# A change to a kernel

A Trainium2 kernel in raw Bass. Each change is traced through the code before it is run; then its result is given, and at the end why.

## The inputs

From the reference program:

~~~python
kernel_name = 'mk_cond_resid_d4_seqx_r8_7f607d'
~~~

The reference program's inputs, by name, type and shape:

~~~text
x: float32 [128, 32, 128]
itok_B_0_2: int32 [128]
itok_Sx32_0_1023: int32 [32, 32]
condB_uprev: float32 [128]
itok_B_0_7: int32 [128]
itok_B_0_15: int32 [128]
mask_SxS_bk0: bool [32, 32]
mask_Sx32_bk1: bool [32, 32]
L0_cond_W1: float32 [128, 32]
L0_cond_b1: float32 [32]
L0_cond_v: float32 [32]
L1_cond_Wq: float32 [128, 128]
L1_cond_bq: float32 [128]
L1_cond_Wk: float32 [128, 128]
L1_cond_bk: float32 [128]
L1_cond_Wv: float32 [128, 128]
L1_cond_bv: float32 [128]
L1_cond_Wo: float32 [128, 128]
L1_cond_bo: float32 [128]
L2_cond_wi: float32 [512, 128]
L2_cond_wo: float32 [128, 512]
L2_cond_common_wi_a: float32 [16, 128]
L2_cond_common_wi_b: float32 [512, 16]
L2_cond_common_wo_a: float32 [16, 512]
L2_cond_common_wo_b: float32 [128, 16]
L2_cond_experts_wi_a: float32 [8, 16, 128]
L2_cond_experts_wi_b: float32 [8, 512, 16]
L2_cond_experts_wo_a: float32 [8, 16, 512]
L2_cond_experts_wo_b: float32 [8, 128, 16]
L3_cond_fc1_w: float32 [512, 128]
L3_cond_fc1_b: float32 [512]
L3_cond_fc2_w: float32 [96, 512]
L3_cond_fc2_b: float32 [96]
L3_cond_experts_w: float32 [16, 32, 512]
L3_cond_experts_b: float32 [16, 32]
~~~

## The kernel

This version passes the check below. Parts that the changes do not touch are left out, as marked.

~~~python
from contextlib import ExitStack
import concourse.bass as bass
from concourse import mybir
F32 = mybir.dt.float32
F32R = mybir.dt.float32r
I32 = mybir.dt.int32
U8 = mybir.dt.uint8
ALU = mybir.AluOpType
ACT = mybir.ActivationFunctionType
AX = mybir.AxisListType
P = 128
B = 128
S = 32
D = 128
Q4 = P // S
G = 4
TOK = G * P
NBLK = B * S // TOK
ROWS = G * Q4
TILES = B // Q4
A0 = 32
TH = 3
H = 16
DH = D // H
HG = 4
H4 = H // HG
F = 512
FC = F // P
RANK = 16
E2 = 8
E3 = 16
PART = 32
SHARED = D - PART
SCALE = DH ** -0.5
NEG = -1e30
LAM_MAX, LAM_RATE, ALPHA = 10.0, 5.0, 2.0
# ... lines 37 to 40 left out
R_IA, R_IB, R_OA, R_OB, R_FB, R_END = 0, D, D + F, D + 2 * F, 2 * D + 2 * F, 3 * D + 2 * F
# ... lines 42 to 44 left out
EARLY = W_END + R_END + I_END
DMA_ROWS = [r for r in range(ROWS) if r % Q4 != Q4 - 1]
def cond_resid_kernel(nc, xt, xn, ints, bools, cols, attn_w, rank_w, ffn_w, fc2t, e3t, out):
    with ExitStack() as ctx:
        def sb(name, shape, dt=F32):
            return ctx.enter_context(nc.sbuf_tensor(name, shape, dt))
        def bank(name):
            return ctx.enter_context(nc.psum_tensor(name, [P, 512], F32))
        def sem(name):
            return ctx.enter_context(nc.semaphore(name))
# ... lines 55 to 71 left out
        def parts(name, shape):
            return sb(name + "_h", shape, F32R), sb(name + "_l", shape, F32R)
        ffn_p = parts("ffn", [P, N_END])
# ... lines 75 to 89 left out
        bias = sb("bias", [P, TILES, S])
# ... lines 91 to 95 left out
        bo_eff = sb("bo_eff", [D, 1])
# ... lines 97 to 100 left out
        l0s = sb("l0s", [P, G, S])
        l0e = sb("l0e", [P, G, S])
        l0m, l0d, l0r = sb("l0m", [P, G]), sb("l0d", [P, G]), sb("l0r", [P, G])
        l0c = sb("l0c", [P, G])
        poolT = sb("poolT", [P, G, S])
        x1T = sb("x1T", [D, TOK])
        bqk = sb("bqk", [P, 2])
        qT = sb("qT", [P, TOK])
        kb = sb("kb", [P, H4, TOK])
        vb = sb("vb", [P, G, H, Q4, DH + 1])
        sc = sb("sc", [P, 2, H, S])
        rmax = sb("rmax", [P, 2, H])
        ex = sb("ex", [P, 2, H, S])
# ... lines 114 to 117 left out
        x2T = sb("x2T", [D, TOK])
        x2p = parts("x2", [D, TOK])
        lowm = sb("lowm", [P, TOK])
        lowp = parts("lowp", [P, TOK])
        outn = lowm[:, :].rearrange("p (g d) -> p g d", g=G)
        x3T = sb("x3T", [D, TOK])
        x3p = parts("x3", [D, TOK])
        x3b = sb("x3b", [D, TOK])
        x3n = sb("x3n", [P, TOK])
        hT = sb("hT", [P, FC, TOK])
        hid = sb("hid", [P, FC, TOK])
        btmp = sb("btmp", [P, TILES, S])
        rw = sb("rw", [P, ROWS, FC, D])
        o_s = sb("o_s", [P, G, D])
        pooled = ctx.enter_context(nc.psum_tensor("pooled", [P, Q4, 512], F32))
        pA0, pA1, pS1, pB1 = (pooled[:, q, :] for q in range(Q4))
        pS0, pV, pB0, pB2 = (bank(n) for n in ("pS0", "pV", "pB0", "pB2"))
        pS = [pS0, pS1]
        GIN = [pS0, pB2, pB1, pS1]
        WOUT = [[pB1, pA0, pB0, pB2], [pB1, pS0, pB0, pB2]]
        ld_cols, ld_ints, ld_bools, ld_scorer, ld_w1 = (
            sem("ld_cols"), sem("ld_ints"), sem("ld_bools"), sem("ld_scorer"), sem("ld_w1"))
        ld_attn, ld_rank, ld_ffn, ld_rw = sem("ld_attn"), sem("ld_rank"), sem("ld_ffn"), sem("ld_rw")
        ld_xT, ld_xN, st_out = sem("ld_xT"), sem("ld_xN"), sem("st_out")
        prep = sem("prep")
        w_high, w_low = sem("w_high"), sem("w_low")
        prep_act, prep_pe, prep_pool = sem("prep_act"), sem("prep_pe"), sem("prep_pool")
        ids_sb = sem("ids_sb")
        tables, vblk_sb, busy_sb = sem("tables"), sem("vblk_sb"), sem("busy_sb")
        h_ps, th_sb, s_ps = sem("h_ps"), sem("th_sb"), sem("s_ps")
        l0_step, l0_exp, pool_ps, x1_sb = (
            sem("l0_step"), sem("l0_exp"), sem("pool_ps"), sem("x1_sb"))
        q_ps, k_ps, v_ps = sem("q_ps"), sem("k_ps"), sem("v_ps")
        bqk_sb, q_sb, k_sb, v_sb = sem("bqk_sb"), sem("q_sb"), sem("k_sb"), sem("v_sb")
        sc_begun, sc_ps, sc_sb, mx_sb = sem("sc_begun"), sem("sc_ps"), sem("sc_sb"), sem("mx_sb")
        sub_sb, ex_sb, pt_sb, pv_ps = sem("sub_sb"), sem("ex_sb"), sem("pt_sb"), sem("pv_ps")
        rc_sb, on_sb, o_sb = sem("rc_sb"), sem("on_sb"), sem("o_sb")
        wo_ps, x2_sb, x2h_sb, x2l_sb = sem("wo_ps"), sem("x2_sb"), sem("x2h_sb"), sem("x2l_sb")
        low_ps, low_sb, lowl_sb = sem("low_ps"), sem("low_sb"), sem("lowl_sb")
        hid_ps, hid_sb, rwo_sb = sem("hid_ps"), sem("hid_sb"), [sem("rwo_sb%d" % g) for g in range(G)]
        aT_ps, aT_sb, bpair_sb, weff_ps, weff_sb = (
            sem("aT_ps"), sem("aT_sb"), sem("bpair_sb"), sem("weff_ps"), sem("weff_sb"))
        out_ps, outn_sb, outT_ps = sem("out_ps"), sem("outn_sb"), sem("outT_ps")
# ... lines 161 to 163 left out
        end_ps, end_sb, row_ps = sem("end_ps"), sem("end_sb"), sem("row_ps")
        rw_sb, fin_ps, res_sb = sem("rw_sb"), sem("fin_ps"), sem("res_sb")
        def at(eng, s, value):
            if isinstance(value, int) and value <= 0:
                return
            eng.wait_ge(s, value)
        N_FFN, N_RW = 2, 1 + FC
        PREP_VEC = [0]
        def bias_steps(first, last):
            n = last - first
            def by_token(x):
                return x[:, :].unsqueeze(1).to_broadcast([P, n, S])
            def by_tile(x):
                return x[:, first:last].unsqueeze(2).to_broadcast([P, n, S])
# ... lines 178 to 183 left out
            def load_xT(i):
                at(sp, x1_sb, i)
                sp.dma_start(xT[:, :], xt[i]).then_inc(ld_xT, 16)
            def load_xN(i):
                at(sp, pool_ps, i)
                sp.dma_start(xN[:, :, :], xn[i]).then_inc(ld_xN, 16)
            def load_x(i):
                load_xT(i)
                load_xN(i)
            def store(i):
                at(sp, res_sb, i + 1)
                sp.dma_start(out[i], o_s[:, :, :]).then_inc(st_out, 16)
# ... lines 196 to 236 left out
            def step(ins):
                ids_made[0] += 1
                ins.then_inc(ids_sb, 1)
                pool.wait_ge(ids_sb, ids_made[0])
            def wrap(col, width, n):
                x, t = intf[:, col:col + width], under[:, 0:width]
                step(pool.tensor_scalar(t, x, 0.0, float(n), ALU.is_lt, ALU.mult))
                step(pool.tensor_tensor(x, x, t, ALU.add))
                step(pool.tensor_scalar(x, x, 0.0, float(n - 1), ALU.max, ALU.min))
# ... lines 246 to 269 left out
            def third_layer_ids():
                wrap(I_E3, B, E3)
                step(pool.tensor_scalar(oh3[:, :], intf[0:E3 + 1, I_E3:I_E3 + B], cols_s[0:E3 + 1, C_E3:C_E3 + 1],
                                        None, ALU.is_equal))
                assert ids_made[0] == IDS_OH3
            def second_layer_ids():
                wrap(I_E2, B, E2)
                step(pool.tensor_copy(e2i[:, :], intf[:, I_E2:I_E2 + B]))
            def later_ids():
                step(pool.tensor_scalar(oh2[:, :], intf[:, I_E2:I_E2 + B], cols_s[:, C_E2:C_E2 + 1], ALPHA,
                                        ALU.is_equal, ALU.mult))
                step(pool.tensor_copy(e3i[:, :], intf[:, I_E3:I_E3 + B]))
                assert ids_made[0] == IDS_END
            def values_home():
                pool.memset(vb[:, :, :, :, :], 0.0).then_inc(prep_pool, 1)
                pool.wait_ge(prep_pool, 1)
                for q in range(Q4):
                    pool.memset(vb[S * q:S * q + S, :, :, q, DH:DH + 1], 1.0).then_inc(prep_pool, 1)
                pool.wait_ge(prep_pool, 1 + Q4)
# ... lines 289 to 294 left out
            def subtract_max(i, g):
                at(pool, mx_sb, G * i + g + 1)
                pool.tensor_tensor(sc[:, g % 2, :, :], sc[:, g % 2, :, :],
                                   rmax[:, g % 2, :].unsqueeze(2).to_broadcast([P, H, S]),
                                   ALU.subtract).then_inc(sub_sb, 1)
# ... lines 300 to 323 left out
            def weight_lows(to, first, width, n):
                at(pool, w_high, n)
                pool.tensor_tensor(ffn_p[1][:, to:to + width], ffn_s[:, first:first + width],
                                   ffn_p[0][:, to:to + width], ALU.subtract).then_inc(w_low, 1)
# ... lines 328 to 343 left out
            def step_of(n):
                at(pool, x3b_sb, n - 1)
                if isinstance(n, int) and n == 1:
                    pool.wait_ge(weff_sb, E2)
                    pool.wait_ge(w_low, 3)
                out_weights(n - 1)
                if isinstance(n, int) and n == 1:
                    pool.wait_ge(ld_rw, 16 * N_RW)
                subtract_max(n, 0)
                subtract_max(n, 1)
                expert_weights(n - 1, 0)
                subtract_max(n, 2)
                expert_weights(n - 1, 1)
                subtract_max(n, 3)
                expert_weights(n - 1, 2)
                expert_weights(n - 1, 3)
                biased_x3(n - 1)
# ... lines 361 to 368 left out
        def _(act):
# ... lines 370 to 372 left out
            act.wait_ge(ld_cols, 16)
            act.activation(lam[:, :], cols_s[:, C_U:C_U + TILES], ACT.Exp, scale=-LAM_RATE).then_inc(prep_act, 1)
            def tanh(i):
                at(act, h_ps, i + 1)
                act.activation(th[:, :], pV[:, 0:P], ACT.Tanh, bias=scorer_s[:, 0:1]).then_inc(th_sb, 1)
            def l0_exps(i):
                at(act, l0_step, L0_STEPS * i + 3)
                act.activation(l0e[:, :, :], l0s[:, :, :], ACT.Exp).then_inc(l0_exp, 1)
            def queries(i):
                at(act, q_ps, i + 1)
                at(act, sc_ps, HG * i)
                act.activation(qT[:, :], pA1[:, :], ACT.Identity, bias=bqk[:, 0:1]).then_inc(q_sb, 1)
            def values(i):
                at(act, v_ps, i + 1)
                for q in range(Q4):
                    part = slice(S * q, S * q + S)
                    act.activation(vb[part, :, :, q, 0:DH].rearrange("p g h d -> p (g h) d"),
                                   pV[part, :].rearrange("p (n d) -> p n d", d=DH), ACT.Copy).then_inc(v_sb, 1)
            def exps(i, g):
                t = G * i + g
                at(act, sub_sb, t + 1)
                at(act, pt_sb, t - 1)
                act.activation(ex[:, g % 2, :, :], sc[:, g % 2, :, :], ACT.Exp).then_inc(ex_sb, 1)
            def relu(i, c):
                at(act, hid_ps, FC * i + c + 1)
                act.activation(hid[:, c, :], [pB1, pB2, pB0, pB1][c][:, :], ACT.Relu).then_inc(hid_sb, 1)
            def gelu(i, c):
                at(act, g_ps, FC * i + c + 1)
                act.activation(hT[:, c, :], GIN[c][:, :], ACT.Gelu,
                               bias=cols_s[:, C_FC1B + c:C_FC1B + c + 1]).then_inc(g_sb, 1)
            def out_rows(i):
                at(act, out_ps, G * (i + 1))
                act.activation(outn[:, :, :].rearrange("p g d -> p (g d)"), pB2[:, :], ACT.Copy).then_inc(outn_sb, 1)
            def out_factor():
                act.wait_ge(aT_ps, 1)
                act.activation(aT[:, :], pA1[:, :], ACT.Copy).then_inc(aT_sb, 1)
            def expert_out(half, j):
                act.wait_ge(weff_ps, Q4 * half + j + 1)
                act.activation(weff[:, 2 * j:2 * j + 2, 2 * half:2 * half + 2, :].rearrange("p k c d -> p c k d"),
                               WOUT[half][j][:, :].rearrange("p (c k d) -> p c k d", c=2, k=2),
                               ACT.Copy).then_inc(weff_sb, 1)
            def x2_high(i):
                at(act, x2_sb, i + 1)
                act.activation(x2p[0][:, :], x2T[:, :], ACT.Copy).then_inc(x2h_sb, 1)
            def table(n, function):
                at(act, tables, 2 * n - (2 if function is ACT.Exp else 1))
                act.activation(spare[:, :], cols_s[:, C_IOTA:C_IOTA + 1], function).then_inc(tables, 1)
            def weight_highs(to, first, width):
                act.activation(ffn_p[0][:, to:to + width], ffn_s[:, first:first + width], ACT.Copy).then_inc(w_high, 1)
            def token_major(i, ps=pB0):
                at(act, x3t_ps, i + 1)
                act.activation(x3n[:, :], ps[:, :], ACT.Copy).then_inc(x3n_sb, 1)
            def next_x():
                act.wait_ge(x1_sb, 1)
                act.dma_start(xT[:, :], xt[1]).then_inc(ld_xT, 16)
                act.wait_ge(pool_ps, 1)
                act.dma_start(xN[:, :, :], xn[1]).then_inc(ld_xN, 16)
# ... lines 430 to 447 left out
            exps(0, 0)
            weight_highs(N_FC1, W_FC1, F)
            exps(0, 1)
            out_factor()
            tanh(1)
            exps(0, 2)
            l0_exps(1)
            expert_out(0, 0)
            expert_out(0, 1)
            exps(0, 3)
            expert_out(0, 2)
            expert_out(0, 3)
            act.wait_ge(prep, P_PRODUCTS)
            weight_highs(N_I, W_I, F)
            expert_out(1, 0)
            expert_out(1, 1)
            expert_out(1, 2)
            expert_out(1, 3)
            x2_high(0)
            def step_of(n, last, next_block=True):
                queries(n)
                table(n, ACT.Exp)
                if next_block:
                    tanh(n + 1)
                if last is not None:
                    token_major(last)
                if next_block:
                    l0_exps(n + 1)
                exps(n, 0)
                values(n)
                exps(n, 1)
                relu(n - 1, 0)
                relu(n - 1, 1)
                exps(n, 2)
                relu(n - 1, 2)
                relu(n - 1, 3)
                exps(n, 3)
                table(n, ACT.Gelu)
                out_rows(n - 1)
                x2_high(n)
                for c in range(FC):
                    gelu(n - 1, c)
# ... lines 490 to 502 left out
        def _(pe):
            mm = pe.matmul
            def keep_busy(n, ps, w):
                for _ in range(n):
                    mm(ps[:, :], w[:, 0:P], w[:, 0:TOK], start=True, stop=True)
# ... lines 508 to 514 left out
            def scorer_out(i):
                at(pe, th_sb, i + 1)
                at(pe, q_sb, i)
                mm(pA1[:, 0:P], vblk[:, :], th[:, :], start=True, stop=True).then_inc(s_ps, 1)
            def pooling(i):
                at(pe, ld_xN, 16 * (i + 1))
                at(pe, l0_step, L0_STEPS * (i + 1))
                at(pe, k_sb, i)
                for g in range(G):
                    for q in range(Q4):
                        k = slice(S * q, S * q + S)
                        last = mm(pooled[:, q, S * g:S * g + S], xN[k, g, :], poolT[k, g, :], start=True, stop=True)
                last.then_inc(pool_ps, 1)
            def project(i, ps, w, done):
                at(pe, x1_sb, i + 1)
                mm(ps[:, :], w[:, :], x1T[:, :], start=True, stop=True).then_inc(done, 1)
            def queries(i):
                project(i, pA1, wq_s, q_ps)
            def keys(i):
                project(i, pA0, wk_s, k_ps)
            def values(i):
                at(pe, th_sb, (1 if i == 0 else min(i + 2, NBLK)) if isinstance(i, int) else i + 2)
                for g in range(G):
                    last = mm(pV[:, P * g:P * g + P], x1T[:, P * g:P * g + P], wv_s[:, :], start=True, stop=True)
                last.then_inc(v_ps, 1)
            def by_head(ps):
                return ps[:, :].rearrange("p (h g t) -> p h g t", h=H4, g=G)
# ... lines 542 to 558 left out
            def weigh(i, hg):
                at(pe, pt_sb, HG * i + hg + 1)
                if hg == 0:
                    at(pe, v_sb, Q4 * (i + 1))
                if hg == 2:
                    at(pe, on_sb, HG * i + 2)
                w = Q4 * (DH + 1)
                for g in range(G):
                    for h4 in range(H4):
                        at_col = (hg % 2) * G * w + g * w
                        last = mm(pV[S * h4:S * h4 + S, at_col:at_col + w], pt[:, hg % 2, G * h4 + g, :],
                                  vb[:, g, H4 * hg + h4, :, :], start=True, stop=True)
                last.then_inc(pv_ps, 1)
            def attn_out(i):
                at(pe, o_sb, i + 1)
                mm(pV[:, :], wo_s[:, :], oT[:, :, :], start=True, stop=True).then_inc(wo_ps, 1)
            def parts3(ps, w, x, start, stop, low=None):
                mm(ps, w[0], x[0], start=start, stop=False)
                mm(ps, w[1], x[0], start=False, stop=False)
                if low is not None:
                    at(pe, *low)
                return mm(ps, w[0], x[1], start=False, stop=stop)
            def weight(first, c=0):
                return [w[:, first + P * c:first + P * c + P] for w in ffn_p]
            def chunk(pair, c):
                return [w[:, c, :] for w in pair]
            def whole(pair):
                return [w[:, :] for w in pair]
            HID = [pB1, pB2, pB0, pB1]
            def low(i):
                at(pe, x2h_sb, i + 1)
                at(pe, x3_sb, 2 * i - 1)
                parts3(pB0[:, :], weight(N_EIA), whole(x2p), True, True, (x2l_sb, i + 1)).then_inc(low_ps, 1)
            def hidden(i, c):
                if c == 1:
                    at(pe, res_sb, i - 1 if isinstance(i, int) and i == NBLK - 1 else i)
                if c == 2:
                    at(pe, x3n_sb, i - 1 if isinstance(i, int) and i == NBLK - 1 else i)
                if c == 3:
                    at(pe, hid_sb, FC * i + 1)
                parts3(HID[c][:, :], weight(N_I, c), whole(x2p), True, False)
            def hidden_expert(i, c):
                at(pe, low_sb, 2 * (i + 1))
                parts3(HID[c][:, :], weight(N_EIB, c), whole(lowp), False, True, (lowl_sb, i + 1)).then_inc(hid_ps, 1)
            def out_rows(i):
                at(pe, hid_sb, FC * (i + 1))
                for g in range(G):
                    at(pe, rwo_sb[g], 16 * len(DMA_ROWS) // G * (i + 1))
                    at(pe, rwp_sb, G * i + g + 1)
                    for c in range(FC):
                        for q in range(Q4):
                            tok = slice(P * g + S * q, P * g + S * q + S)
                            last = mm(pB2[S * q:S * q + S, P * g:P * g + P], hid[:, c, tok],
                                      rwo[:, Q4 * g + q, c, :], start=(c == 0), stop=(c == FC - 1))
                    last.then_inc(out_ps, 1)
            def out_turn(i):
                at(pe, outn_sb, i + 1)
                for g in range(G):
                    last = pe.transpose(pB0[:, P * g:P * g + P], outn[:, g, :], ident[:, :])
                last.then_inc(outT_ps, 1)
            def out_factor():
                pe.wait_ge(ld_ffn, 16 * N_FFN)
                pe.wait_ge(q_sb, 1)
                for c in range(FC):
                    last = pe.transpose(pA1[:, P * c:P * c + P], ffn_s[:, W_EOA + P * c:W_EOA + P * c + P],
                                        ident[:, :])
                last.then_inc(aT_ps, 1)
            def base_out(half, j):
                if half == 0 and j == 0:
                    pe.wait_ge(prep, P_WO)
                if half == 0 and j == 1:
                    pe.wait_ge(k_sb, 1)
                if half == 0 and j == 2:
                    pe.wait_ge(prep, P_PRODUCTS)
                if half == 0 and j == 3:
                    pe.wait_ge(prep, P_FBIAS)
                if half == 1 and j == 1:
                    pe.wait_ge(sc_sb, 3)
                elif half == 1:
                    pe.wait_ge(weff_sb, j + 1)
                first = 2 * half
                base = ffn_s[:, W_O + P * first:W_O + P * first + 2 * P]
                mm(WOUT[half][j][:, :], ident[:, :],
                   base.rearrange("p (c d) -> p c d", c=2).unsqueeze(2).to_broadcast([P, 2, 2, D]),
                   start=True, stop=False)
            def pairs_out(half):
                if half == 0:
                    pe.wait_ge(aT_sb, 1)
                    pe.wait_ge(bpair_sb, 3)
                for c in range(2):
                    for j in range(Q4):
                        k = slice(S * j, S * j + S)
                        first = P * (2 * half + c)
                        last = mm(WOUT[half][j][:, 2 * P * c:2 * P * c + 2 * P], aT[k, first:first + P],
                                  bpair[k, :, :], start=False, stop=(c == 1))
                        if c == 1:
                            last.then_inc(weff_ps, 1)
            def fc1(i):
                at(pe, x3_sb, 2 * (i + 1))
                for c in range(FC - 1):
                    if c == 0:
                        at(pe, sc_sb, G * NBLK if isinstance(i, int) and i == NBLK - 1 else G * (i + 2))
                    if c == 2:
                        at(pe, x1_sb, min(i + 3, NBLK) if isinstance(i, int) else i + 3)
                    high, low_part = weight(N_FC1, c)
                    mm(GIN[c][:, :], high, x3p[0][:, :], start=True, stop=False)
                    mm(GIN[c][:, :], low_part, x3p[0][:, :], start=False, stop=False)
                at(pe, x3l_sb, i + 1)
                for c in range(FC - 1):
                    mm(GIN[c][:, :], weight(N_FC1, c)[0], x3p[1][:, :], start=False, stop=True).then_inc(g_ps, 1)
                parts3(GIN[FC - 1][:, :], weight(N_FC1, FC - 1), whole(x3p), True, True).then_inc(g_ps, 1)
            def token_major(i, ps=pB0):
                at(pe, x3b_sb, i + 1)
                if not (isinstance(i, int) and i >= NBLK - 2):
                    at(pe, low_sb, 2 * (i + 2) - 1)
                for g in range(G):
                    last = pe.transpose(ps[:, P * g:P * g + P], x3b[:, P * g:P * g + P], ident[:, :])
                last.then_inc(x3t_ps, 1)
            def final(i, g, ps=pB2):
                if g == 0:
                    at(pe, rw_sb, ROWS * (i + 1))
                    at(pe, g_sb, FC * (i + 1))
                for c in range(FC):
                    for q in range(Q4):
                        tok = slice(P * g + S * q, P * g + S * q + S)
                        last = mm(ps[S * q:S * q + S, P * g:P * g + P], hT[:, c, tok],
                                  rw[:, Q4 * g + q, c, :], start=(c == 0), stop=(c == FC - 1))
                if ps is not pB2:
                    last.then_inc(row_ps, 1)
                elif g == G - 1:
                    last.then_inc(fin_ps, 1)
            LAST = [pV, pA1, pA0, pS0]
            def final_by_chunk(i):
                at(pe, rw_sb, ROWS * (i + 1))
                at(pe, x3n_sb, i)
                at(pe, res_sb, i)
                for c in range(FC):
                    at(pe, g_sb, FC * i + c + 1)
                    for g in range(G):
                        for q in range(Q4):
                            tok = slice(P * g + S * q, P * g + S * q + S)
                            last = mm(LAST[g][S * q:S * q + S, 0:P], hT[:, c, tok],
                                      rw[:, Q4 * g + q, c, :], start=(c == 0), stop=(c == FC - 1))
                        if c == FC - 1:
                            last.then_inc(end_ps, 1)
            def factor(first, width):
                return rank_s[0:RANK, first:first + width]
            def prepare_wi():
                mm(pB0[:, :], factor(R_IA, D), factor(R_IB, F), start=True, stop=True).then_inc(prep_pe, 1)
            def prepare_wo():
                for c in range(FC):
                    last = mm(pB1[:, P * c:P * c + P], factor(R_OA + P * c, P), factor(R_OB, D), start=True, stop=True)
                last.then_inc(prep_pe, 1)
                mm(pB2[:, 0:1], wo_s[:, :], cols_s[:, C_BV:C_BV + 1], start=True, stop=True).then_inc(prep_pe, 1)
            def prepare_last_bias():
                pe.wait_ge(ids_sb, IDS_OH3)
                mm(pB2[:, P:P + B], rank_s[:, R_FB:R_END], oh3[:, :], start=True, stop=True).then_inc(prep_pe, 1)
            pe.wait_ge(busy_sb, 1)
            keep_busy(9, pS0, x2p[0])
            pe.wait_ge(ld_w1, 16)
            pe.sem_inc(fin_ps, 1)
            scorer_in(0)
            keep_busy(2, pS0, x2p[0])
            pe.wait_ge(vblk_sb, 1 + Q4)
            scorer_out(0)
            keep_busy(14, pS0, x2p[0])
            pooling(0)
            keep_busy(2, pS0, x2p[0])
            pe.wait_ge(ld_attn, 16)
            keys(0)
            queries(0)
            values(0)
            pe.wait_ge(ld_rank, 16)
            pe.wait_ge(ld_cols, 16)
# ... lines 733 to 749 left out
            scorer_out(1)
            base_out(0, 2)
            base_out(0, 3)
            pairs_out(0)
            weigh(0, 1)
            base_out(1, 0)
            base_out(1, 1)
            weigh(0, 2)
            weigh(0, 3)
            base_out(1, 2)
            base_out(1, 3)
            pairs_out(1)
            pe.wait_ge(w_high, 2)
            attn_out(0)
            pe.wait_ge(weff_sb, 5)
            pooling(1)
            pe.wait_ge(weff_sb, 6)
            keep_busy(4, pS0, ffn_p[0])
            def step_of(n, last, next_block=True):
                if last is None:
                    pe.wait_ge(weff_sb, 2 * Q4)
                    pe.wait_ge(w_low, 1)
                low(n - 1)
                queries(n)
                keys(n)
                if last is not None:
                    token_major(last)
                if next_block:
                    scorer_in(n + 1)
                if last is not None:
                    final(last, 0)
                    final(last, 1)
                else:
                    pe.wait_ge(w_low, 3)
                    hidden(n - 1, 0)
                    hidden_expert(n - 1, 0)
                if next_block:
                    scorer_out(n + 1)
                if last is not None:
                    final(last, 2)
                scores(n, 0)
                if last is not None:
                    final(last, 3)
                values(n)
                if last is not None:
                    hidden(n - 1, 0)
                    hidden_expert(n - 1, 0)
                scores(n, 1)
                hidden(n - 1, 1)
                hidden_expert(n - 1, 1)
                weigh(n, 0)
                hidden(n - 1, 2)
                hidden_expert(n - 1, 2)
                weigh(n, 1)
                hidden(n - 1, 3)
                hidden_expert(n - 1, 3)
                weigh(n, 2)
                out_rows(n - 1)
                weigh(n, 3)
                if next_block:
                    pooling(n + 1)
                out_turn(n - 1)
                attn_out(n)
                fc1(n - 1)
            step_of(1, None)
            with pe.Fori(2, NBLK - 1) as n:
                step_of(n, n - 2)
            step_of(NBLK - 1, NBLK - 3, False)
            low(NBLK - 1)
            final(NBLK - 2, 0, pA0)
            final(NBLK - 2, 1, pA0)
            for c in range(FC):
                hidden(NBLK - 1, c)
                hidden_expert(NBLK - 1, c)
            final(NBLK - 2, 2, pA0)
            out_rows(NBLK - 1)
            final(NBLK - 2, 3, pA0)
            out_turn(NBLK - 1)
            token_major(NBLK - 2, pA1)
            keep_busy(2, pS0, ffn_p[0])
            fc1(NBLK - 1)
            token_major(NBLK - 1, pB0)
            final_by_chunk(NBLK - 1)
        @block.vector
        def _(dve):
            tt, ts, stt = dve.tensor_tensor, dve.tensor_scalar, dve.scalar_tensor_tensor
            def step(ins):
                PREP_VEC[0] += 1
                ins.then_inc(prep, 1)
                dve.wait_ge(prep, PREP_VEC[0])
            def prepare_pooling():
                dve.wait_ge(ld_ints, 16)
                step(dve.tensor_copy(intf[:, :], ints_s[:, :]))
                assert PREP_VEC[0] == P_INTS
                step(ts(cnt[:, :], intf[:, I_TYPE:I_TYPE + TILES], 0.0, None, ALU.is_equal))
                step(stt(neg_c[:, :], intf[:, I_TYPE:I_TYPE + TILES], 1.0, cnt[:, :], ALU.is_equal, ALU.subtract))
                dve.wait_ge(ld_cols, 16)
                mask_tokens(0, TILES)
                count_tokens(0, G)
            def mask_tokens(first, last):
                n = last - first
                step(tt(masked[:, first:last, :], cols_s[:, C_SIGN:C_SIGN + S].unsqueeze(1).to_broadcast([P, n, S]),
                        neg_c[:, first:last].unsqueeze(2).to_broadcast([P, n, S]), ALU.is_equal))
            def count_tokens(first, last):
                c = cnt[:, first:last]
                step(dve.tensor_reduce(c, masked[:, first:last, :], AX.X, ALU.add))
                step(ts(c, c, -1.0, float(S), ALU.mult, ALU.add))
            def prepare_hits():
                dve.wait_ge(ids_sb, IDS_IDX)
                step(tt(hits[:, :, :], idxm[:, :].unsqueeze(1).to_broadcast([P, S, S]),
                        cols_s[:, C_IOTA:C_IOTA + S].unsqueeze(2).to_broadcast([P, S, S]), ALU.is_equal))
            def prepare_counts():
                step(dve.tensor_reduce(ntab[:, :], hits[:, :, :], AX.X, ALU.add))
                step(ts(ctab[:, :], ntab[:, :], 1.0, None, ALU.max))
                assert PREP_VEC[0] == P_COUNT
                step(ts(ztab[:, :], ntab[:, :], -0.5, -2 * NEG, ALU.add, ALU.mult))
                step(ts(ntab[:, :], mk[:, 0:S], -1.0, None, ALU.add))
            def prepare_bias():
                dve.wait_ge(prep_act, 2)
                dve.wait_ge(ids_sb, IDS_LAM)
                step(tt(ltab[:, :], ltab[:, :], ztab[:, :], ALU.min))
                for args in bias_steps(0, G):
                    step(tt(*args))
            def later_bias(first, last):
                for args in bias_steps(first, last):
                    step(tt(*args))
            def prepare_product(first, ps, n):
                dve.wait_ge(prep_pe, n)
                dve.wait_ge(ld_ffn, 16 * N_FFN)
                w = ffn_s[:, first:first + F]
                step(stt(w, ps[:, :], ALPHA, w, ALU.mult, ALU.add))
            def prepare_biases():
                dve.wait_ge(prep_pe, 4)
                step(tt(bo_eff[:, :], pB2[:, 0:1], cols_s[:, C_BO:C_BO + 1], ALU.add))
                step(dve.tensor_copy(fbias[:, :], pB2[:, P:P + B]))
                assert PREP_VEC[0] == P_FBIAS
            def pool_weights(i, part):
                n = L0_STEPS * i
                if part == 0:
                    at(dve, s_ps, i + 1)
                    stt(l0s[:, :, :], masked[:, bass.ds(G * i, G), :], NEG,
                        pA1[:, 0:P].rearrange("p (g l) -> p g l", g=G), ALU.mult, ALU.add).then_inc(l0_step, 1)
                    at(dve, l0_step, n + 1)
                    dve.tensor_reduce(l0m[:, :], l0s[:, :, :], AX.X, ALU.max).then_inc(l0_step, 1)
                    at(dve, l0_step, n + 2)
                    tt(l0s[:, :, :], l0s[:, :, :], l0m[:, :].unsqueeze(2).to_broadcast([P, G, S]),
                       ALU.subtract).then_inc(l0_step, 1)
                    return
                at(dve, l0_exp, i + 1)
                dve.tensor_reduce(l0d[:, :], l0e[:, :, :], AX.X, ALU.add).then_inc(l0_step, 1)
                at(dve, l0_step, n + 4)
                tt(l0r[:, :], l0d[:, :], cnt[:, bass.ds(G * i, G)], ALU.mult).then_inc(l0_step, 1)
                at(dve, l0_step, n + 5)
                dve.reciprocal(l0c[:, :], l0r[:, :]).then_inc(l0_step, 1)
                at(dve, l0_step, n + 6)
                tt(l0e[:, :, :], l0e[:, :, :], l0c[:, :].unsqueeze(2).to_broadcast([P, G, S]),
                   ALU.mult).then_inc(l0_step, 1)
                at(dve, l0_step, n + 7)
                dve.transpose(poolT[:, :, :], l0e[:, :, :]).then_inc(l0_step, 1)
            def x1(i):
                at(dve, pool_ps, i + 1)
                at(dve, x2_sb, i)
                by_slot = lambda x: x[:, :].rearrange("p (g q s) -> p q g s", g=G, q=Q4)
                tt(by_slot(x1T), pooled[:, :, 0:P].rearrange("p q (g s) -> p q g s", g=G), by_slot(xT),
                   ALU.add).then_inc(x1_sb, 1)
            def keys(i):
                at(dve, k_ps, i + 1)
                stt(kb[:, :, :], pA0[:, :].unsqueeze(1).to_broadcast([P, H4, TOK]), bqk[:, 1:2],
                    cols_s[:, C_HEAD:C_HEAD + H4].unsqueeze(2).to_broadcast([P, H4, TOK]),
                    ALU.add, ALU.mult).then_inc(k_sb, 1)
            def score_max(i, g):
                t = G * i + g
                at(dve, sc_ps, t + 1)
                at(dve, ex_sb, t - 1)
                stt(sc[:, g % 2, :, :].rearrange("p (h g) t -> p h (g t)", h=H4),
                    pS[g % 2][:, :].rearrange("p (h t) -> p h t", h=H4), SCALE,
                    bias[:, bass.ds(G * i, G), :].rearrange("p (o g) t -> p o (g t)", o=1).to_broadcast([P, H4, P]),
                    ALU.mult, ALU.add).then_inc(sc_sb, 1)
                at(dve, sc_sb, t + 1)
                dve.tensor_reduce(rmax[:, g % 2, :], sc[:, g % 2, :, :], AX.X, ALU.max).then_inc(mx_sb, 1)
            def turn(i, g):
                t = G * i + g
                at(dve, ex_sb, t + 1)
                at(dve, pv_ps, t - 1)
                dve.transpose(pt[:, g % 2, :, :], ex[:, g % 2, :, :]).then_inc(pt_sb, 1)
            def normalise(i, pair):
                n = G // 2 * i + pair
                at(dve, pv_ps, 2 * n + 2)
                sums = pV[:, 0:2 * H * (DH + 1)].rearrange("p (n d) -> p n d", d=DH + 1)
                dve.reciprocal(rc[:, :, :, :].rearrange("p u g q -> p (u g q)"), sums[:, :, DH]).then_inc(rc_sb, 1)
                at(dve, rc_sb, n + 1)
                for u in range(2):
                    tt(on[:, :, :, 2 * pair + u, :],
                       sums[:, H * u:H * u + H, 0:DH].rearrange("p (g q) d -> p g q d", q=Q4),
                       rc[:, u, :, :].unsqueeze(3).to_broadcast([P, G, Q4, DH]), ALU.mult).then_inc(on_sb, 1)
                if pair == 0:
                    return
                at(dve, on_sb, 2 * n + 2)
                dve.transpose(oT[:, :, :], on[:, :, :, :, :].rearrange("p g q a d -> p g (q a d)")).then_inc(o_sb, 1)
            def x2(i):
                at(dve, wo_ps, i + 1)
                stt(x2T[:, :], pV[:, :], bo_eff[:, 0:1], x1T[:, :], ALU.add, ALU.add).then_inc(x2_sb, 1)
            def x2_low(i):
                at(dve, x2h_sb, i + 1)
                tt(x2p[1][:, :], x2T[:, :], x2p[0][:, :], ALU.subtract).then_inc(x2l_sb, 1)
            def rows_of(x, i):
                return x[:, bass.ds(ROWS * i, ROWS)].unsqueeze(2).to_broadcast([P, ROWS, S])
            def by_row(x):
                return x[:, :].rearrange("p (r s) -> p r s", s=S)
            def mask_low(i):
                at(dve, low_ps, i + 1)
                tt(by_row(lowm), by_row(pB0), rows_of(oh2, i), ALU.mult).then_inc(low_sb, 1)
                at(dve, low_sb, 2 * i + 1)
                dve.tensor_copy(lowp[0][:, :], lowm[:, :]).then_inc(low_sb, 1)
                at(dve, low_sb, 2 * i + 2)
                tt(lowp[1][:, :], lowm[:, :], lowp[0][:, :], ALU.subtract).then_inc(lowl_sb, 1)
            def x3(i):
                at(dve, outT_ps, i + 1)
                tt(x3T[:, :], pB0[:, :], x2T[:, :], ALU.add).then_inc(x3_sb, 1)
                at(dve, x3_sb, 2 * i + 1)
                dve.tensor_copy(x3p[0][:, :], x3T[:, :]).then_inc(x3_sb, 1)
                at(dve, x3_sb, 2 * i + 2)
                tt(x3p[1][:, :], x3T[:, :], x3p[0][:, :], ALU.subtract).then_inc(x3l_sb, 1)
            def result(i):
                at(dve, fin_ps, i + 2)
                at(dve, x3n_sb, i + 1)
                at(dve, st_out, 16 * (i + 1))
                tt(o_s[:, :, :].rearrange("p g d -> p (g d)"), pB2[:, :], x3n[:, :], ALU.add).then_inc(res_sb, 1)
            dve.memset(x2p[0][:, :].bitcast(F32), 1.0).then_inc(busy_sb, 1)
            dve.wait_ge(busy_sb, 1)
            def result_from(i, ps):
                at(dve, x3n_sb, i + 1)
                at(dve, st_out, 16 * (i + 1))
                tt(o_s[:, :, :].rearrange("p g d -> p (g d)"), ps[:, :], x3n[:, :], ALU.add).then_inc(res_sb, 1)
            def result_of_group(g):
                at(dve, end_ps, g + 1)
                if g == 0:
                    at(dve, x3n_sb, NBLK)
                    at(dve, st_out, 16 * NBLK)
                tt(o_s[:, g, :], [pV, pA1, pA0, pS0][g][:, 0:P], x3n[:, P * g:P * g + P], ALU.add).then_inc(end_sb, 1)
            prepare_pooling()
            pool_weights(0, 0)
            pool_weights(0, 1)
            x1(0)
            prepare_hits()
            prepare_counts()
# ... lines 996 to 1006 left out
            prepare_biases()
            turn(0, 1)
            score_max(0, 3)
            count_tokens(G, TILES)
            pool_weights(1, 0)
            turn(0, 2)
            normalise(0, 0)
            pool_weights(1, 1)
            turn(0, 3)
            normalise(0, 1)
            later_bias(G, 2 * G)
            x2(0)
            x1(1)
            x2_low(0)
            def step_of(n, last, next_block=True):
                if last is not None:
                    x2_low(n - 1)
                if last is None:
                    dve.wait_ge(ids_sb, IDS_END)
                mask_low(n - 1)
                keys(n)
                if next_block:
                    pool_weights(n + 1, 0)
                score_max(n, 0)
                score_max(n, 1)
                if last is not None:
                    result(last)
                turn(n, 0)
                score_max(n, 2)
                turn(n, 1)
                score_max(n, 3)
                turn(n, 2)
                normalise(n, 0)
                if next_block:
                    pool_weights(n + 1, 1)
                if last is None:
                    later_bias(2 * G, TILES)
                turn(n, 3)
                normalise(n, 1)
                x3(n - 1)
                x2(n)
                if next_block:
                    x1(n + 1)
            step_of(1, None)
            with dve.Fori(2, NBLK - 1) as n:
                step_of(n, n - 2)
            step_of(NBLK - 1, NBLK - 3, False)
            x2_low(NBLK - 1)
            mask_low(NBLK - 1)
# ... lines 1056 to 1060 left out
IDS_IDX = 7
IDS_LAM = 11
IDS_OH3 = 15
IDS_END = 21
P_INTS = 1
P_COUNT = 9
P_WO = 16
P_PRODUCTS = 17
P_FBIAS = 19
L0_STEPS = 8
def kernel(**inputs):
# ... lines 1072 to 1075 left out
    def ca(x):
        return np.ascontiguousarray(x)
    def quads(x):
        return np.tile(x, (Q4, 1))
    def by_tile(x):
        return np.repeat(x.reshape(TILES, Q4).T, S, axis=0)
# ... lines 1082 to 1103 left out
    cols[0:TH * A0, C_B1] = np.tile(a["L0_cond_b1"], TH)
    cols[0:TH * A0, C_V:C_V + P] = np.tile(a["L0_cond_v"][:, None], (TH, P))
    cols[:, C_IDENT:C_END] = np.eye(P)
    attn_w = np.concatenate([np.tile(a["L0_cond_W1"], (1, TH)), a["L1_cond_Wq"].T, a["L1_cond_Wk"].T,
# ... lines 1108 to 1132 left out
    for name in arrays:
        arrays[name] = ca(arrays[name])
        args[name] = nc.dram_tensor(name + "_dram", arrays[name].shape, mybir.dt.from_np(arrays[name].dtype),
                                    kind="ExternalInput").ap()
    out = nc.dram_tensor("out_dram", (NBLK, P, G, D), F32, kind="ExternalOutput").ap()
# ... lines 1138 to 1142 left out
~~~

## The check

Each version is built for the chip and then run in the instruction-level simulator with its race detector on. The run must end, and the outputs must be finite and agree with the reference within bounds. A version can fail by a data race, a semaphore race, a deadlock, NaN or inf, wrong values, a read of memory that it has not written, or a refusal by the build. The simulator fills memory that was never written with NaN and refuses most reads of bytes that still belong to an earlier tile.

## Change 1, to the kernel above

~~~diff
--- before.py
+++ after.py
@@ -104,6 +104,7 @@
         l0c = sb("l0c", [P, G])
         poolT = sb("poolT", [P, G, S])
         x1T = sb("x1T", [D, TOK])
+        x1b = sb("x1b", [D, TOK])
         bqk = sb("bqk", [P, 2])
         qT = sb("qT", [P, TOK])
         kb = sb("kb", [P, H4, TOK])
@@ -122,18 +123,19 @@
         outn = lowm[:, :].rearrange("p (g d) -> p g d", g=G)
         x3T = sb("x3T", [D, TOK])
         x3p = parts("x3", [D, TOK])
-        x3b = sb("x3b", [D, TOK])
-        x3n = sb("x3n", [P, TOK])
+        x3bn = sb("x3bn", [P, 2, TOK])
+        x3b, x3n = (x3bn[:, k, :] for k in range(2))
+        btmp = x3bn[:, :, :].rearrange("p k (t s) -> p (k t) s", s=S)
         hT = sb("hT", [P, FC, TOK])
         hid = sb("hid", [P, FC, TOK])
-        btmp = sb("btmp", [P, TILES, S])
         rw = sb("rw", [P, ROWS, FC, D])
         o_s = sb("o_s", [P, G, D])
         pooled = ctx.enter_context(nc.psum_tensor("pooled", [P, Q4, 512], F32))
-        pA0, pA1, pS1, pB1 = (pooled[:, q, :] for q in range(Q4))
-        pS0, pV, pB0, pB2 = (bank(n) for n in ("pS0", "pV", "pB0", "pB2"))
+        pA0, pA1, pS0, pS1 = (pooled[:, q, :] for q in range(Q4))
+        pV, pB0, pB1, pB2 = (bank(n) for n in ("pV", "pB0", "pB1", "pB2"))
         pS = [pS0, pS1]
-        GIN = [pS0, pB2, pB1, pS1]
+        GIN = [pB1, pB2, pS0, pS1]
+        OUT = [pB2, pB1]
         WOUT = [[pB1, pA0, pB0, pB2], [pB1, pS0, pB0, pB2]]
         ld_cols, ld_ints, ld_bools, ld_scorer, ld_w1 = (
             sem("ld_cols"), sem("ld_ints"), sem("ld_bools"), sem("ld_scorer"), sem("ld_w1"))
@@ -145,8 +147,8 @@
         ids_sb = sem("ids_sb")
         tables, vblk_sb, busy_sb = sem("tables"), sem("vblk_sb"), sem("busy_sb")
         h_ps, th_sb, s_ps = sem("h_ps"), sem("th_sb"), sem("s_ps")
-        l0_step, l0_exp, pool_ps, x1_sb = (
-            sem("l0_step"), sem("l0_exp"), sem("pool_ps"), sem("x1_sb"))
+        l0_step, l0_exp, x1b_sb, pool_ps, x1_sb = (
+            sem("l0_step"), sem("l0_exp"), sem("x1b_sb"), sem("pool_ps"), sem("x1_sb"))
         q_ps, k_ps, v_ps = sem("q_ps"), sem("k_ps"), sem("v_ps")
         bqk_sb, q_sb, k_sb, v_sb = sem("bqk_sb"), sem("q_sb"), sem("k_sb"), sem("v_sb")
         sc_begun, sc_ps, sc_sb, mx_sb = sem("sc_begun"), sem("sc_ps"), sem("sc_sb"), sem("mx_sb")
@@ -378,6 +380,10 @@
             def l0_exps(i):
                 at(act, l0_step, L0_STEPS * i + 3)
                 act.activation(l0e[:, :, :], l0s[:, :, :], ACT.Exp).then_inc(l0_exp, 1)
+            def biased_x1(i):
+                at(act, x1_sb, i + 1)
+                at(act, x2_sb, i)
+                act.activation(x1b[:, :], x1T[:, :], ACT.Identity, bias=bo_eff[:, 0:1]).then_inc(x1b_sb, 1)
             def queries(i):
                 at(act, q_ps, i + 1)
                 at(act, sc_ps, HG * i)
@@ -401,8 +407,10 @@
                 act.activation(hT[:, c, :], GIN[c][:, :], ACT.Gelu,
                                bias=cols_s[:, C_FC1B + c:C_FC1B + c + 1]).then_inc(g_sb, 1)
             def out_rows(i):
-                at(act, out_ps, G * (i + 1))
-                act.activation(outn[:, :, :].rearrange("p g d -> p (g d)"), pB2[:, :], ACT.Copy).then_inc(outn_sb, 1)
+                for half in range(2):
+                    k = slice(2 * P * half, 2 * P * half + 2 * P)
+                    at(act, out_ps, G * i + 2 * half + 2)
+                    act.activation(lowm[:, k], OUT[half][:, k], ACT.Copy).then_inc(outn_sb, 1)
             def out_factor():
                 act.wait_ge(aT_ps, 1)
                 act.activation(aT[:, :], pA1[:, :], ACT.Copy).then_inc(aT_sb, 1)
@@ -451,6 +459,8 @@
             out_factor()
             tanh(1)
             exps(0, 2)
+            act.wait_ge(prep, P_FBIAS)
+            biased_x1(0)
             l0_exps(1)
             expert_out(0, 0)
             expert_out(0, 1)
@@ -466,6 +476,7 @@
             x2_high(0)
             def step_of(n, last, next_block=True):
                 queries(n)
+                biased_x1(n)
                 table(n, ACT.Exp)
                 if next_block:
                     tanh(n + 1)
@@ -520,6 +531,7 @@
                 at(pe, ld_xN, 16 * (i + 1))
                 at(pe, l0_step, L0_STEPS * (i + 1))
                 at(pe, k_sb, i)
+                at(pe, sc_sb, G * i)
                 for g in range(G):
                     for q in range(Q4):
                         k = slice(S * q, S * q + S)
@@ -600,20 +612,23 @@
             def hidden_expert(i, c):
                 at(pe, low_sb, 2 * (i + 1))
                 parts3(HID[c][:, :], weight(N_EIB, c), whole(lowp), False, True, (lowl_sb, i + 1)).then_inc(hid_ps, 1)
-            def out_rows(i):
-                at(pe, hid_sb, FC * (i + 1))
-                for g in range(G):
+            def out_rows(i, *groups):
+                if groups[0] == 0:
+                    at(pe, hid_sb, FC * (i + 1))
+                for g in groups:
+                    ps = OUT[g // 2]
                     at(pe, rwo_sb[g], 16 * len(DMA_ROWS) // G * (i + 1))
                     at(pe, rwp_sb, G * i + g + 1)
                     for c in range(FC):
                         for q in range(Q4):
                             tok = slice(P * g + S * q, P * g + S * q + S)
-                            last = mm(pB2[S * q:S * q + S, P * g:P * g + P], hid[:, c, tok],
+                            last = mm(ps[S * q:S * q + S, P * g:P * g + P], hid[:, c, tok],
                                       rwo[:, Q4 * g + q, c, :], start=(c == 0), stop=(c == FC - 1))
                     last.then_inc(out_ps, 1)
             def out_turn(i):
-                at(pe, outn_sb, i + 1)
                 for g in range(G):
+                    if g % 2 == 0:
+                        at(pe, outn_sb, 2 * i + g // 2 + 1)
                     last = pe.transpose(pB0[:, P * g:P * g + P], outn[:, g, :], ident[:, :])
                 last.then_inc(outT_ps, 1)
             def out_factor():
@@ -633,7 +648,7 @@
                 if half == 0 and j == 3:
                     pe.wait_ge(prep, P_FBIAS)
                 if half == 1 and j == 1:
-                    pe.wait_ge(sc_sb, 3)
+                    pe.wait_ge(x1_sb, 2)
                 elif half == 1:
                     pe.wait_ge(weff_sb, j + 1)
                 first = 2 * half
@@ -656,10 +671,8 @@
             def fc1(i):
                 at(pe, x3_sb, 2 * (i + 1))
                 for c in range(FC - 1):
-                    if c == 0:
+                    if c == 2:
                         at(pe, sc_sb, G * NBLK if isinstance(i, int) and i == NBLK - 1 else G * (i + 2))
-                    if c == 2:
-                        at(pe, x1_sb, min(i + 3, NBLK) if isinstance(i, int) else i + 3)
                     high, low_part = weight(N_FC1, c)
                     mm(GIN[c][:, :], high, x3p[0][:, :], start=True, stop=False)
                     mm(GIN[c][:, :], low_part, x3p[0][:, :], start=False, stop=False)
@@ -687,7 +700,7 @@
                     last.then_inc(row_ps, 1)
                 elif g == G - 1:
                     last.then_inc(fin_ps, 1)
-            LAST = [pV, pA1, pA0, pS0]
+            LAST = [pV, pA1, pA0, pB1]
             def final_by_chunk(i):
                 at(pe, rw_sb, ROWS * (i + 1))
                 at(pe, x3n_sb, i)
@@ -753,25 +766,22 @@
             pairs_out(0)
             weigh(0, 1)
             base_out(1, 0)
+            pe.wait_ge(weff_sb, 2)
+            pooling(1)
+            weigh(0, 2)
+            base_out(1, 2)
+            weigh(0, 3)
+            base_out(1, 3)
             base_out(1, 1)
-            weigh(0, 2)
-            weigh(0, 3)
-            base_out(1, 2)
-            base_out(1, 3)
+            attn_out(0)
             pairs_out(1)
-            pe.wait_ge(w_high, 2)
-            attn_out(0)
-            pe.wait_ge(weff_sb, 5)
-            pooling(1)
-            pe.wait_ge(weff_sb, 6)
-            keep_busy(4, pS0, ffn_p[0])
             def step_of(n, last, next_block=True):
+                queries(n)
+                keys(n)
                 if last is None:
                     pe.wait_ge(weff_sb, 2 * Q4)
                     pe.wait_ge(w_low, 1)
                 low(n - 1)
-                queries(n)
-                keys(n)
                 if last is not None:
                     token_major(last)
                 if next_block:
@@ -803,11 +813,13 @@
                 weigh(n, 1)
                 hidden(n - 1, 3)
                 hidden_expert(n - 1, 3)
-                weigh(n, 2)
-                out_rows(n - 1)
-                weigh(n, 3)
                 if next_block:
                     pooling(n + 1)
+                out_rows(n - 1, 0, 1)
+                weigh(n, 2)
+                out_rows(n - 1, 2)
+                weigh(n, 3)
+                out_rows(n - 1, 3)
                 out_turn(n - 1)
                 attn_out(n)
                 fc1(n - 1)
@@ -822,7 +834,7 @@
                 hidden(NBLK - 1, c)
                 hidden_expert(NBLK - 1, c)
             final(NBLK - 2, 2, pA0)
-            out_rows(NBLK - 1)
+            out_rows(NBLK - 1, *range(G))
             final(NBLK - 2, 3, pA0)
             out_turn(NBLK - 1)
             token_major(NBLK - 2, pA1)
@@ -908,7 +920,8 @@
                 dve.transpose(poolT[:, :, :], l0e[:, :, :]).then_inc(l0_step, 1)
             def x1(i):
                 at(dve, pool_ps, i + 1)
-                at(dve, x2_sb, i)
+                at(dve, v_ps, i)
+                at(dve, x1b_sb, i)
                 by_slot = lambda x: x[:, :].rearrange("p (g q s) -> p q g s", g=G, q=Q4)
                 tt(by_slot(x1T), pooled[:, :, 0:P].rearrange("p q (g s) -> p q g s", g=G), by_slot(xT),
                    ALU.add).then_inc(x1_sb, 1)
@@ -948,7 +961,8 @@
                 dve.transpose(oT[:, :, :], on[:, :, :, :, :].rearrange("p g q a d -> p g (q a d)")).then_inc(o_sb, 1)
             def x2(i):
                 at(dve, wo_ps, i + 1)
-                stt(x2T[:, :], pV[:, :], bo_eff[:, 0:1], x1T[:, :], ALU.add, ALU.add).then_inc(x2_sb, 1)
+                at(dve, x1b_sb, i + 1)
+                tt(x2T[:, :], pV[:, :], x1b[:, :], ALU.add).then_inc(x2_sb, 1)
             def x2_low(i):
                 at(dve, x2h_sb, i + 1)
                 tt(x2p[1][:, :], x2T[:, :], x2p[0][:, :], ALU.subtract).then_inc(x2l_sb, 1)
@@ -986,7 +1000,7 @@
                 if g == 0:
                     at(dve, x3n_sb, NBLK)
                     at(dve, st_out, 16 * NBLK)
-                tt(o_s[:, g, :], [pV, pA1, pA0, pS0][g][:, 0:P], x3n[:, P * g:P * g + P], ALU.add).then_inc(end_sb, 1)
+                tt(o_s[:, g, :], [pV, pA1, pA0, pB1][g][:, 0:P], x3n[:, P * g:P * g + P], ALU.add).then_inc(end_sb, 1)
             prepare_pooling()
             pool_weights(0, 0)
             pool_weights(0, 1)
@@ -1010,21 +1024,21 @@
             count_tokens(G, TILES)
             pool_weights(1, 0)
             turn(0, 2)
+            pool_weights(1, 1)
             normalise(0, 0)
-            pool_weights(1, 1)
             turn(0, 3)
+            x1(1)
             normalise(0, 1)
             later_bias(G, 2 * G)
             x2(0)
-            x1(1)
             x2_low(0)
             def step_of(n, last, next_block=True):
                 if last is not None:
                     x2_low(n - 1)
                 if last is None:
                     dve.wait_ge(ids_sb, IDS_END)
+                keys(n)
                 mask_low(n - 1)
-                keys(n)
                 if next_block:
                     pool_weights(n + 1, 0)
                 score_max(n, 0)
@@ -1033,20 +1047,20 @@
                     result(last)
                 turn(n, 0)
                 score_max(n, 2)
+                if next_block:
+                    pool_weights(n + 1, 1)
                 turn(n, 1)
                 score_max(n, 3)
                 turn(n, 2)
                 normalise(n, 0)
-                if next_block:
-                    pool_weights(n + 1, 1)
                 if last is None:
                     later_bias(2 * G, TILES)
                 turn(n, 3)
+                if next_block:
+                    x1(n + 1)
                 normalise(n, 1)
                 x3(n - 1)
                 x2(n)
-                if next_block:
-                    x1(n + 1)
             step_of(1, None)
             with dve.Fori(2, NBLK - 1) as n:
                 step_of(n, n - 2)
~~~

### Trace

1. Hunks in order.
- New SBUF `x1b` [128,512].
- `x3b`, `x3n`, `btmp` now alias one tensor `x3bn`. `pooled` banks become pA0, pA1, pS0, pS1; pB1 stands alone. `GIN = [pB1, pB2, pS0, pS1]`, `OUT = [pB2, pB1]`.
- New semaphore `x1b_sb`.
- ACT `biased_x1`: reads x1T, bo_eff, writes x1b.
- ACT `out_rows`: two halves, `outn_sb` +2 per block.
- ACT prologue and loop call `biased_x1`.
- PE `pooling` waits `sc_sb >= G*i`.
- PE `out_rows` by groups into `OUT`; `out_turn` waits per half.
- `base_out(1,1)` waits `x1_sb >= 2`.
- `fc1`: `sc_sb` wait moves to c==2, `x1_sb` wait dropped.
- `LAST[3]` = pB1, on PE and DVE.
- PE prologue reordered; `w_high`, `weff_sb` 5 and 6 waits and `keep_busy` removed.
- PE `step_of`: queries, keys before `low`; pooling earlier; `out_rows` split.
- DVE `x1` waits `v_ps`, `x1b_sb`; `x2` reads x1b; DVE order changed.

2. Constants: NBLK = 4096/512 = 8, HG = G = FC = 4. `x3bn` holds 2×512 = 1024 elements, `btmp` needs 32×32 = 1024. PSUM stays 4+4 banks. SBUF: +2 KiB for x1b, −4 KiB for btmp. All new operands are fp32 on ACT, DVE, PE, with one PSUM input in `x2`; legal.

3. Is x1b ordered? `biased_x1(n)` waits `x1_sb >= n+1` and `x2_sb >= n`, so the reader `x2(n-1)` is complete. `x2(n)` waits `x1b_sb >= n+1`. `bo_eff` is written in `prepare_biases`, covered by `prep >= P_FBIAS`. `x1(n+1)` overwrites x1T after `v_ps >= n+1` (values is the last PE reader; matmuls finish in order, per the Trainium skill, "TensorE: Matmul & The Clock Gate") and `x1b_sb >= n+1`. Closed.

4. Prologue, pooling(1) writes columns 0:128 of pA0, pA1, pS0, pS1.
- pA0: `base_out(0,1)`/`pairs_out(0)` read by `expert_out(0,1)`; `weff_sb >= 2` closes it.
- pA1: `out_factor` read done via `aT_sb` in `pairs_out(0)`; `pool_weights(1,0)` done via `l0_step >= 16`.
- pS0, pS1: `sc_sb >= 4`.
`base_out(1,1)` writes pS0 after `x1_sb >= 2`, the read of pooled. Closed.

5. Prologue deadlock? pooling(1) needs `l0_step` 16 from `pool_weights(1,1)`, which follows `turn(0,2)` (`pv_ps >= 1`, `ex_sb >= 3`) and needs `l0_exps(1)`. ACT reaches it after `prep >= 19`, `x1_sb >= 1`, `l0_step >= 11`; all precede on DVE. `weigh(0,2)` needs `on_sb >= 2` from `normalise(0,0)`, needing `pv_ps >= 2` from `weigh(0,1)`, already issued. `x1(1)` needs `pool_ps` 2, `v_ps` 1, `x1b_sb` 1. `base_out(1,0/2/3)` need `weff_sb` 1, 3, 4, which ACT gives after `exps(0,3)`; that needs `pt_sb >= 2`. No cycle. The removed `w_high >= 2` guarded `keep_busy` on ffn_p[0]; `low(0)` still waits `w_low >= 1`, and pool's `weight_lows` waits `w_high`.

6. Step 1 of the loop: `queries(1)` writes pA1 and `keys(1)` pA0 after `x1_sb >= 2`; `pairs_out(1)` uses pB1, pS0, pB0, pB2, untouched by them. `low(0)` writes pB0 after `weff_sb >= 8`. Safe. For n ≥ 2, `queries(n)` waits `x1_sb >= n+1`, so `x1(n)` has left pooled. DVE `keys(n)` overwrites kb: earlier `score_max(n-1,3)` waited `sc_ps >= 4n`, so the scores that read kb are done.

7. Loop, pooling(n+1), n=2: waits `l0_step >= 32`, `k_sb >= 3`, `sc_sb >= 12`. `score_max(2,3)` needs scores issued from PE; `scores` is left out, only `scores(n,0)` and `(n,1)` are called, both earlier. `pool_weights(3,1)` follows `turn(2,0)` and `score_max(2,2)`; `l0_exps(3)` precedes `exps(2,0)` on ACT. `score_max(2,3)` follows `turn(2,1)` (`pv_ps >= 8`, previous step) and needs `ex_sb >= 10`. No cycle. pA1's ACT reader `queries(2)` is covered by `scorer_out(3)` waiting `q_sb >= 3`. pS1 was read by `gelu(0,3)` in step 1; `final(0,0)` waited `g_sb >= 4` earlier in step 2. At n=1 no gelu precedes. Closed.

8. `fc1(n-1)` writes pS0, pS1 while `x1(n+1)` may read pooled? `fc1` waits `x3_sb >= 2n`. On DVE `x1(n+1)` now precedes `normalise(n,1)`, whose transpose waits `on_sb >= 2n'+2`, increments from later DVE instructions, and then `x3(n-1)`. The DVE queue is strict FIFO (the Trainium skill, "PSUM — Partial Sum Buffer"), and `x3`'s completion increments come after these waits. `attn_out(n)` also waits `o_sb`. Ordered through `x3_sb`.

9. `fc1` c=0 writes pB1, c=1 pB2. Last readers: ACT `out_rows` halves, covered by `out_turn` waiting `outn_sb >= 2i+2`, earlier on PE. `hidden(n-1,0)` into pB1: step n ≥ 2 has `final(last,0)` waiting `g_sb >= 4(n-1)`, covering `gelu(n-2,0)`. `final` into pB2 likewise. Scores into pS0/pS1 follow `final(last,0)` too.

10. `out_rows` groups: 0,1 into pB2, 2,3 into pB1. `hid_sb >= 4n` covers relu reads of pB1 (c=0,3) and pB2 (c=1). ACT reads pB2[:,0:256] at `out_ps >= 4i+2`; PE then writes only pB1 and pV. ACT reads pB1[:,256:512] at `4i+4`. No shared bank. Accumulation per quadrant: `start` at c==0 for each q, each group finished before the next. ACT writes lowm after `mask_low(n-1)` reads: `hidden_expert` waited `lowl_sb` before `out_ps`. `out_turn` reads lowm half 0 while ACT writes half 1, disjoint bytes. `relu(n-1,3)` precedes ACT `out_rows`; `exps(n,3)` needs `pt_sb >= 4n+2`, not dependent on `weigh(n,2)`. `normalise(n,0)` needs only `weigh(n,1)`. No cycle.

11. btmp alias. The last printed use is `later_bias(2G, TILES)` in DVE step 1, each `step` waiting its own `prep`. x3b is written by pool's `biased_x3(0)`, left out; printed `x3(0)` comes after `later_bias` on DVE, so any wait on `x3_sb` orders it. x3n is first written by ACT `token_major(0)` in step 2 after `x3t_ps`, after `x3b_sb`. `bias_steps` is left out; whether it reads btmp before writing is not visible.

12. Tail, n=7. No pooling(8). `low(7)` and `final(6,0,pA0)` wait `g_sb >= 28` before `hidden(7,0)` writes pB1. `out_rows(7,0..3)` waits `hid_sb >= 32`. The ACT tail is left out; its `out_rows(7)` gives `outn_sb` 15, 16, matching `out_turn(7)`. `fc1(7)` writes pB1 after that, pS0 after `keep_busy` on the same engine. `final_by_chunk`: `LAST[3]` = pB1 = GIN[0]; c=0 waits `g_sb >= 29`, so `gelu(7,0)` has left pB1 before the write. gelu 1..3 read pB2, pS0, pS1, none in `LAST`. Accumulation into pB1 starts with `start=True` at c=0.

13. Counts: `x1b_sb` has 8 increments, waits up to 8; `v_ps >= i` has one source; `x1_sb >= 2` is reached by `x1(1)` only. No ambiguous wait.

14. No printed line gives a race, cycle or wrong value; x2 = pV + (x1 + bo_eff) differs only in rounding. The riskiest new access is `fc1` writing pS0/pS1 after `x1(n+1)` reads pooled, closed by `at(pe, x3_sb, 2 * (i + 1))` with the new DVE order; the btmp alias rests partly on unseen lines. The version is expected to pass.

Verdict before the run: it passes the check (chance of passing: 66 in 100).

### Result

The version failed with a data race.

~~~text
PsumBankConflict: PSUM bank conflict (core 0): DVE READ(pooled) and the earlier PE WRITE(pooled) both use PSUM bank 2, partitions 0-31, and nothing orders them: the earlier instruction is PE instruction #48 and engine DVE is only synchronized with PE instructions through #46.
Prior Instruction I-2559 :  PE Matmult out=[dt.float32@pooled_set+1024:[[2048, 128], [1, 512]]] in=[dt.float32r@x2_h_set:[[512, 128], [1, 512]], dt.float32r@x2_h_set:[[512, 128], [1, 128]]] start_tensor_calc=True stop_tensor_calc=True tile_size=(128, 128) tile_position=(0, 0) 
Current Instruction I-4242 : DVE TensorTensor wait:S[pool_ps]>=1 out=[dt.float32@x1T_set:[[512, 128], [32, 4], [128, 4], [1, 32]]] in=[dt.float32@pooled_set:[[2048, 128], [512, 4], [1, 128]], dt.float32@xT_set:[[512, 128], [32, 4], [128, 4], [1, 32]]] op=AluOpType.add  update:S[x1_sb]++1
~~~

## Trying a fix

The message sets the DVE TensorTensor of `x1(0)`, which waits `pool_ps >= 1` and reads all four banks of `pooled`, against PE instruction #48, a full-width matmul at `pooled_set+1024` whose operands are both `x2_h`. Offset 1024 is bank 2, now pS0. The change made pS0 a slice of `pooled`; before, it was a separate bank. The writer is `keep_busy(2, pS0, x2p[0])` right after `pooling(0)`: it follows the `pool_ps` increment, so DVE is synchronized only through #46. It also overwrites the pooled sums. The repair needs a bank outside `pooled` with no live data: pB1 is now separate, and its printed later writers are on PE too. The earlier prologue calls precede `pooling(0)` on PE, and the tail call follows `g_sb >= 28`, so they stay.

~~~diff
--- before.py
+++ after.py
@@ -737,5 +737,5 @@
             keep_busy(14, pS0, x2p[0])
             pooling(0)
-            keep_busy(2, pS0, x2p[0])
+            keep_busy(2, pB1, x2p[0])
             pe.wait_ge(ld_attn, 16)
             keys(0)
~~~

The two filler matmuls no longer touch `pooled`, so nothing on PE writes bank 2 between `pooling(0)` and the wait for `x1_sb >= 1` in `keys(0)`. pB1 is first needed by `prepare_wo`, which starts afresh on the same queue. No count or space changes. The remaining risk is a later fault hidden by this early one, above all in the left-out prologue lines, `bias_steps` or the pool's use of x3b; the printed orders look closed. Chance of passing: 82 in 100.

The patched version passed the check.

The run confirms that the fourth filler call's write to pS0 was the fault and that the printed race is gone. The patched version was not run on a chip. The patch cures: the write leaves `pooled`, no wait is added and no part of the change is given up. That `prepare_wo` is the first need of pB1 rests on left-out lines. No other printed `keep_busy` call needs mending.

## Why change 1 failed

The rule is in the message and in the Trainium skill, "PSUM — Partial Sum Buffer": two engines on one bank × quadrant at the same time raise `PSUM_COLLISION`, so such accesses must be ordered. Before the change pS0 was a separate `bank("pS0")` that `x1` never read, which kept the same prologue line safe. A chip could be harmed (not run): besides a possible collision, the `start=True` matmul overwrites columns 0:128 of bank 2, which hold the pooled result for q = 2, and nothing makes `x1(0)` read them first.

The trace in hindsight. Step 1 recorded "`pooled` banks become pA0, pA1, pS0, pS1", but the prologue was then followed from the changed hunks onward. Step 4 opens with "Prologue, pooling(1) writes columns 0:128 of pA0, pA1, pS0, pS1"; no step visited `pooling(0)` and `x1(0)`. The unchanged filler matmuls around `pooling(0)` were left unexamined, although the bank assignment under them had changed.

Listing every printed use of pS0 would have shown three `keep_busy(…, pS0, x2p[0])` calls before `pooling(0)`, harmless by PE order, and one directly after it. That one has no `x1_sb` wait, unlike `keys(0)` and `queries(0)`, which get it from `project`.

Step 14's "No printed line gives a race" is therefore false. Two smaller statements are also false, without bearing on the result. Step 5 says ACT gives `weff_sb` 1, 3 and 4 after `exps(0,3)`, but 1 comes from `expert_out(0, 0)`, which precedes it. Step 12 says `low(7)` waits `g_sb >= 28`, but of the two calls it names only `final(6,0,pA0)` has that wait.

To carry over. When a change moves a PSUM name into a tensor that another engine reads as a whole, list every write to that name, including unchanged warm-up matmuls and the first block, and find for each the wait or queue order that keeps it out of the span between the producer's first write and the reader's completion.
